# A change to a kernel

A Trainium2 kernel in raw Bass. Each change is traced through the code before it is run; then its result is given, and at the end why.

## The inputs

From the reference program:

~~~python
kernel_name = 'mk_xattn_seq_d2_seqx_r4_8b08bb'
~~~

The reference program's inputs, by name, type and shape:

~~~text
x: float32 [8, 112, 512]
ctx_2048: float32 [8, 375, 512]
mask_BxS2_bf1: bool [8, 375]
L0_xattn_ln1_w: float32 [512]
L0_xattn_ln1_b: float32 [512]
L0_xattn_q_w: float32 [512, 512]
L0_xattn_q_b: float32 [512]
L0_xattn_k_w: float32 [512, 512]
L0_xattn_k_b: float32 [512]
L0_xattn_v_w: float32 [512, 512]
L0_xattn_v_b: float32 [512]
L0_xattn_cproj_w: float32 [512, 512]
L0_xattn_cproj_b: float32 [512]
L0_xattn_ln2_w: float32 [512]
L0_xattn_ln2_b: float32 [512]
L0_xattn_fc_w: float32 [512, 2048]
L0_xattn_fc_b: float32 [2048]
L0_xattn_proj_w: float32 [2048, 512]
L0_xattn_proj_b: float32 [512]
L1_xattn_ln1_scale: float32 [512]
L1_xattn_ln1_offset: float32 [512]
L1_xattn_wq1: float32 [512, 2048]
L1_xattn_bq1: float32 [2048]
L1_xattn_wk1: float32 [512, 2048]
L1_xattn_bk1: float32 [2048]
L1_xattn_wv1: float32 [512, 2048]
L1_xattn_bv1: float32 [2048]
L1_xattn_wo1: float32 [2048, 512]
L1_xattn_bo1: float32 [512]
L1_xattn_bias_k1: float32 [1, 1, 16, 128]
L1_xattn_bias_v1: float32 [1, 1, 16, 128]
L1_xattn_ln2_scale: float32 [512]
L1_xattn_ln2_offset: float32 [512]
L1_xattn_wq2: float32 [512, 2048]
L1_xattn_bq2: float32 [2048]
L1_xattn_wk2: float32 [512, 2048]
L1_xattn_bk2: float32 [2048]
L1_xattn_wv2: float32 [512, 2048]
L1_xattn_bv2: float32 [2048]
L1_xattn_wo2: float32 [2048, 512]
L1_xattn_bo2: float32 [512]
L1_xattn_bias_k2: float32 [1, 1, 16, 128]
L1_xattn_bias_v2: float32 [1, 1, 16, 128]
L1_xattn_ln_mlp_scale: float32 [512]
L1_xattn_ln_mlp_offset: float32 [512]
L1_xattn_w_fc1: float32 [512, 2048]
L1_xattn_b_fc1: float32 [2048]
L1_xattn_w_fc2: float32 [2048, 512]
L1_xattn_b_fc2: float32 [512]
~~~

## The kernel

This version passes the check below. Parts that the changes do not touch are left out, as marked.

~~~python
from contextlib import ExitStack
import concourse.bass as bass
from concourse import mybir
F32 = mybir.dt.float32
F32R = mybir.dt.float32r
U8 = mybir.dt.uint8
ACT = mybir.ActivationFunctionType
ALU = mybir.AluOpType
AX_X = mybir.AxisListType.X
ds = bass.ds
P = 128
NB = 8
# ... lines 13 to 15 left out
D = 512
DT = D // P
# ... lines 18 to 24 left out
NT = 4
# ... lines 26 to 45 left out
BANDS = 4
# ... lines 47 to 86 left out
        self.batch = att.batch0 + blocks * NB + self.b
# ... lines 88 to 98 left out
        self.block_b = B_V0 if att.layer == 0 else B_L1 + 2 + PER_LAYER * a + group
# ... lines 100 to 130 left out
ATT0 = Attention(0, SUB0, 0, 0, 0)
ATT1 = Attention(1, 1, NB * NT, NB * NT * SUB0, NB)
def wait(eng, sem, value):
    if isinstance(value, int) and value <= 0:
        return
    eng.wait_ge(sem, value)
def build(nc, x_in, ctx_in, kd_in_all, mask_in, blocks_a, blocks_b, vec_a, vec_b, value_rows, value_bias_rows, row_bias, eye, out):
    q_scr = nc.dram_tensor("q_scratch", [GROUPS, NT, P, NB * P], F32).ap()
    o_scr = nc.dram_tensor("o_scratch", [GROUPS, NB, P, NT * LQ], F32).ap()
    ctx_scr = nc.dram_tensor("context", [NB, P, DT * KW], F32).ap()
    kd_scr = nc.dram_tensor("context_by_key_halves", [NB, DT, P, 2 * 3 * P], F32).ap()
    turned_scr = nc.dram_tensor("turned_probabilities", [2, P, BLOCKS * P], F32).ap()
    pex_scr = nc.dram_tensor("extra_probability", [2 * GROUPS, NB, NT * P], F32).ap()
    with ExitStack() as ctx:
        def sb(name, shape, dt=F32):
            return ctx.enter_context(nc.sbuf_tensor(name, shape, dt))
        def sem(name):
            return ctx.enter_context(nc.semaphore(name))
# ... lines 149 to 174 left out
        w_raw = [sb(f"w_raw_{s}", [P, DT, D]) for s in "ab"]
# ... lines 176 to 206 left out
        ps_y = [ps_k, ps_v, *ps_o]
        ps_c = [ps_v, ps_o[1]]
        ps_s0, ps_t0, ps_o0 = [*ps_s, ps_t[1], ps_o[1]], ps_t[0], ps_o[0]
        vecs_in, mask_in_sem = sem("vecs_in"), sem("mask_in")
        x_in_sem = [sem(f"x_in{i}") for i in range(2)]
        ctx_in_sem = [sem(f"ctx_in{i}") for i in range(2)]
# ... lines 213 to 218 stand in the diff
            sem("ln_" + n) for n in ("stat", "agg", "std", "rstd", "xhat", "turn", "act", "hi", "lo"))
        bias_in, bias_add = sem("bias_in"), sem("bias_add")
        q_mm, q_act, q_hi, q_lo = (sem("q_" + n) for n in ("mm", "act", "hi", "lo"))
        q_out = [sem(f"q_out{i}") for i in range(4)]
        q_in = [sem(f"q_in{i}") for i in range(2)]
        cs_hi, cs_lo = sem("cs_hi"), sem("cs_lo")
        k_mm, k_hi, k_lo, k_extra = sem("k_mm"), sem("k_hi"), sem("k_lo"), sem("k_extra")
        v_mm, v_ev = sem("v_mm"), sem("v_ev")
        ctx_out = sem("ctx_out")
        kd_in, kd_out, ct_in, turned_in, extra_out = (
            [sem(f"{n}{i}") for i in range(2)] for n in ("kd_in", "kd_out", "ct_in", "turned_in", "extra_out"))
        ck_in = [sem(f"ck_in{d}") for d in range(DT)]
        block_turn, blocks_out, t_hi = sem("block_turn"), sem("blocks_out"), sem("t_hi")
        last_turn, last_hi, last_lo = sem("last_turn"), sem("last_hi"), sem("last_lo")
        kd_hi, kd_lo = sem("kd_hi"), sem("kd_lo")
        t_lo, c_mm, c_hi, c_lo = sem("t_lo"), sem("c_mm"), sem("c_hi"), sem("c_lo")
        early_hi, early_lo = sem("early_hi"), sem("early_lo")
        extra_ev, extra_in, z_term, z_mm, z_ev = (
            sem(n) for n in ("extra_ev", "extra_in", "z_term", "z_mm", "z_ev"))
        z_out = [sem(f"z_out{i}") for i in range(2)]
        s_mm, s_max, s_exp, s_rcp, s_norm = (sem("s_" + n) for n in ("mm", "max", "exp", "rcp", "norm"))
        key_masked = sem("key_masked")
        t_mm, t_ev, av_mm = sem("t_mm"), sem("t_ev"), sem("av_mm")
        o_ev, o_lo = sem("o_ev"), sem("o_lo")
        p_in = [sem(f"p_in{i}") for i in range(len(OUT_CHUNKS))]
        p_hi, p_lo = sem("p_hi"), sem("p_lo")
        y_mm, x_add = sem("y_mm"), sem("x_add")
        h_mm, h_act, h_hi, h_lo = (sem("h_" + n) for n in ("mm", "act", "hi", "lo"))
        stored = sem("stored")
        act_waited, dve_waited, pool_waited, sp_waited = (sem(n + "_waited") for n in ("act", "dve", "pool", "sp"))
        block = ctx.enter_context(nc.Block())
        def schedule(eng, ln, contexts, query, attend_first, attend, project, mlp):
            ln(0, 0)
            contexts(ATT0, 0)
# ... lines 253 to 260 left out
            for a in range(0, 2):
                ln(2 + a, 5 * RT + 4 * RT * a)
                contexts(ATT1, a)
                for half in range(GROUPS // 2):
                    for slot, first in ((0, A_L1), (1, B_L1)):
# ... lines 266 to 268 left out
                        query(1, a, group, slot, PER_LAYER * a + half + first, 1 + 4 * a + group,
# ... lines 270 to 281 left out
        def pair_of(att, a, group, p, one_batch, final=False):
            for parity in range(2):
                one_batch(Place(att, a, group, p, parity, final))
        def batches_first(eng, prologue, one_batch):
            prologue(Place(ATT0, 0, 0, 0, 0))
            pair_of(ATT0, 0, 0, 0, one_batch)
            for p in range(1, PAIRS - 1):
                pair_of(ATT0, 0, 0, p, one_batch)
# ... lines 290 to 380 left out
        def has_pending(e):
            return not (isinstance(e, int) and e == 0)
        def pending(e):
            if isinstance(e, int) and e == 1:
# ... lines 385 to 420 left out
        def later_rows(norm):
            if norm is None:
                return {}
            if isinstance(norm, int) and norm == 0:
                return {0: (4,), 1: (5, 6)}
            return {0: (5,), 1: (6,)}
        def exists(slot, n):
            return not isinstance(n, int) or n < (N_A, N_B)[slot]
        def cols(att):
            return col_b if att.layer else col_a
        @block.sync
        def _(sp):
            def load_block(slot, n, columns=range(NT)):
                if not exists(slot, n):
# ... lines 435 to 441 stand in the diff
                wait(sp, bias_add, RT * e)
                sp.dma_start(bias_row[:], row_bias[ds(e, 1), :].partition_broadcast(P)).then_inc(bias_in, 16)
                sp.sem_inc(sp_waited, 1)
                if isinstance(e, int) and e == 1:
                    load_block(0, A_M0 + 1, [3])
                if isinstance(e, int) and e in (1, 4):
# ... lines 448 to 451 left out
            def load_context(place):
                wait(sp, cs_lo, DT * (place.batch - 1))
# ... lines 454 to 461 left out
            def load_by_key(place, d):
                wait(sp, c_mm, NT * (place.visit - 1) + d + 1)
                sp.sem_inc(sp_waited, 1)
                sp.dma_start(ckd[:, d, :].bitcast(F32), kd_scr[place.b, d]).then_inc(ck_in[d], 16)
            def contexts(att, a):
# ... lines 467 to 474 left out
                for parity in range(2):
                    load_whole(Place(att, a, 0, 0, parity))
                for d in range(DT):
                    load_by_key(Place(att, a, 0, 0, 0), d)
            def query(layer, a, group, slot, n, step, norm=None, between=None, pieces=range(2 * NT)):
                for i in pieces:
# ... lines 481 to 487 left out
                    if not layer and i == 4:
                        for j in range(4):
                            sp.wait_ge(q_out[j], 16)
                        load_q(Place(ATT0, 0, 0, 0, 0))
# ... lines 492 to 495 left out
            def load_q(place):
                wait(sp, s_mm, place.att.units_before(place.tile - NT))
                n = P if place.att.layer else LQ
                src = q_scr[place.group, :, :, place.b * n:(place.b + 1) * n].rearrange("t p r -> p t r")
                dst = q_by_layer[place.att.layer][place.parity][1].bitcast(F32).rearrange("p (t r) -> p t r", t=NT)
                sp.dma_start(dst, src).then_inc(q_in[place.parity], 16)
# ... lines 502 to 517 left out
            def land(group, a, part=range(len(OUT_CHUNKS))):
                for i in range(2):
                    sp.wait_ge(z_out[i], 16 * 2 * QUADS * (GROUPS * a + group + 1))
                for c in part:
# ... lines 522 to 524 left out
                    src = o_scr[group, b0:b0 + nb].rearrange("b p f -> p b f")
                    sp.sem_inc(sp_waited, 1)
                    sp.dma_start(landing(c).rearrange("p (b f) -> p b f", b=nb), src).then_inc(p_in[c], 16)
            def attend(a):
# ... lines 529 to 539 left out
                def load_extra(place):
                    first = place.quarter - 2
                    for i in range(2):
                        sp.wait_ge(extra_out[i], 16 * (place.pairs + first))
                    wait(sp, z_term, NT * place.quads)
                    sp.sem_inc(sp_waited, 1)
                    src = pex_scr[ds(place.block, 1), ds(place.b - 2 + first, 2)].rearrange("o b f -> o (b f)")
                    sp.dma_start(extra[:, 2 * first * NT * P:(2 * first + 2) * NT * P],
                                 src.partition_broadcast(P)).then_inc(extra_in, 16)
# ... lines 549 to 552 left out
                def load_turned(place):
                    sp.wait_ge(blocks_out, 16 * turned_batches(place) + 16)
                    wait(sp, c_mm, NT * (place.visit - 1))
                    sp.sem_inc(sp_waited, 1)
                    src = turned_scr[place.parity].rearrange("(i a) (s f) -> s a i f", i=BANDS, s=4)
                    for s in range(4):
                        rows = slice(SQUARE * s, SQUARE * (s + 1))
                        dst = pt[place.parity][1][rows, :].bitcast(F32).rearrange("a (i f) -> a i f", i=BANDS)
                        sp.dma_start(dst, src[s]).then_inc(turned_in[place.parity], 16)
# ... lines 562 to 576 left out
                def one_batch(place):
                    for t in range(NT):
# ... lines 579 to 602 left out
                        if place.fetches is not None:
                            load_block(place.fetches, (place.block_a, place.block_b)[place.fetches] + 1, [t])
# ... lines 605 to 614 left out
            def load_by_key_raw(fg):
                for parity in range(2):
                    src = kd_in_all[ds(2 * fg + parity, 1)].rearrange("o p f -> (o p) f")
                    sp.dma_start(ctx_raw[parity][:], src).then_inc(kd_in[parity], 16)
# ... lines 619 to 629 left out
            def mlp(m, fg, e, x0, norm=None, before=None):
                na, nb = mlp_block(m, fg)
                if m == 0:
                    for parity in range(2):
                        sp.wait_ge(kd_lo, 6 * fg + 3 * parity + 3)
                        sp.sem_inc(sp_waited, 1)
                        for s in range(2):
                            dst = kd_scr[2 * fg + parity, :, :, 3 * P * s:3 * P * (s + 1)].rearrange("d p f -> p d f")
                            src = pt[parity][s][:].bitcast(F32).rearrange("p (d f) -> p d f", d=DT)
                            sp.dma_start(dst, src).then_inc(kd_out[parity], 16)
                    if not (isinstance(fg, int) and fg == 3):
# ... lines 641 to 644 left out
                if isinstance(fg, int) and m == 1 and fg == 3:
                    for r in range(RT):
                        sp.wait_ge(x_add, x0 + r + 1)
                        sp.dma_start(out[r * P:(r + 1) * P, :], x[:, r, :]).then_inc(stored, 16)
                    sp.wait_ge(stored, 16 * RT)
            def load_x(i):
                r0, r1 = X_PARTS[i]
                src = x_in[r0 * P:r1 * P, :].rearrange("(r p) d -> p r d", p=P)
                sp.dma_start(x[:, r0:r1, :], src).then_inc(x_in_sem[i], 16)
# ... lines 654 to 660 stand in the diff
            sp.dma_start(prob[0][0:N_CA, 0:P], vec_a).then_inc(vecs_in, 16)
            sp.dma_start(prob[0][:, P:2 * P], vec_b).then_inc(vecs_in, 16)
            sp.dma_start(prob[0][0:32, 2 * P:3 * P], value_rows).then_inc(vecs_in, 16)
            sp.dma_start(prob[0][0:32, 3 * P:4 * P], value_bias_rows).then_inc(vecs_in, 16)
            load_x(0)
            load_first_block(0)
            load_x(1)
            load_context(Place(ATT0, 0, 0, 0, 1))
# ... lines 669 to 671 left out
        def _(pool):
            def split_lo(slot, n, subs=range(NT)):
                if not exists(slot, n):
                    return
                for s in subs:
                    pool.wait_ge(w_hi[slot], 4 * n + s + 1)
                    part = slice(s * P, (s + 1) * P)
                    pool.tensor_tensor(w[slot][1][:, :, part], w_raw[slot][:, :, part], w[slot][0][:, :, part],
# ... lines 680 to 685 stand in the diff
                        add_bias(r)
                    pool.wait_ge(ln_xhat, RT)
                    for r in range(4, RT):
                        add_bias(r)
                    context_lo(Place(ATT0, 0, 0, 0, 1))
                    return
                pool.wait_ge(ln_lo, RT * e + RT)
                split_lo(*pending(e)[0:2])
# ... lines 694 to 698 left out
            def context_lo(place):
                pool.wait_ge(cs_hi, place.batch + 1)
                for c in range(DT):
                    part = slice(c * KW, (c + 1) * KW)
                    pool.tensor_tensor(cs[place.parity][1][:, part], ctx_raw[place.parity][:, part],
                                       cs[place.parity][0][:, part], ALU.subtract).then_inc(cs_lo, 1)
            def whole_lo(place):
                pool.wait_ge(cs_hi, place.batch + 1)
                hi, lo = cs[place.parity]
                for c in range(DT):
                    part = slice(c * KW, (c + 1) * KW)
                    pool.tensor_tensor(lo[:, part], lo[:, part].bitcast(F32), hi[:, part], ALU.subtract).then_inc(cs_lo, 1)
# ... lines 711 to 716 left out
            def attend(a):
                def extra_key(place, t):
                    col = 16 * place.a + NT * place.group + t
                    wait(pool, s_mm, ATT1.units_before(place.tile + t - 1))
# ... lines 721 to 723 left out
                def turned_lo(place):
                    pool.wait_ge(t_hi, turned_batches(place) + 1)
                    for j in range(3):
                        hi, lo = (key_tile(s, place, j) for s in range(2))
                        pool.tensor_tensor(lo, lo.bitcast(F32), hi, ALU.subtract).then_inc(t_lo, 1)
# ... lines 729 to 733 left out
                def one_batch(place):
                    for t in range(NT):
# ... lines 736 to 742 left out
                        if place.split_column(t) is not None:
                            split_lo(0, place.block_a + 1, [place.split_column(t)])
                        split_lo(1, place.block_b, place.split_own(t))
                def epilogue(place):
                    split_lo(1, place.block_b + 1)
                batches(pool, a, prologue, one_batch, epilogue)
            def project(layer, a, group, slot, n, step, x0, norm=None):
                if layer and group + 1 < GROUPS:
                    split_lo(slot, n + 1)
            def mlp(m, fg, e, x0, norm=None, before=None):
                na, nb = mlp_block(m, fg)
                for part in range(6 if m == 0 else 0):
# ... lines 755 to 758 left out
                    pool.tensor_tensor(lo, raw, hi, ALU.subtract).then_inc(kd_lo, 1)
                split_lo(0, na + 1)
                if norm is None:
                    split_lo(1, nb + 1)
            pool.wait_ge(vec_split, 2)
            schedule(pool, ln, skip, skip, attend_first, attend, project, mlp)
        @block.scalar
        def _(act):
# ... lines 767 to 773 stand in the diff
                    act.activation(w[slot][0][:, :, s * P:(s + 1) * P], w_raw[slot][:, :, s * P:(s + 1) * P],
                                   ACT.Identity).then_inc(w_hi[slot], 1)
            def deviation(e, r):
                act.wait_ge(ln_agg, RT * e + r + 1)
                if isinstance(e, int) and (e, r) == (0, 0):
                    act.wait_ge(warm, 1)
                act.sem_inc(act_waited, 1)
                act.activation(std[:, r:r + 1], mean_var[:, r, 1:2], ACT.Sqrt, bias=eps_column[:, 0:1]).then_inc(ln_std, 1)
            def scaled(e, r):
                act.wait_ge(ln_turn, RT * e + r + 1)
                wait(act, ln_lo, RT * e + r - 1)
                act.sem_inc(act_waited, 1)
                for c in range(DT):
                    last = act.activation(o[r % 2][:, c * P:(c + 1) * P], ps_t[r % 2][:, c * P:(c + 1) * P], ACT.Identity,
                                          bias=col_a[:, ds(C_LN + 8 * e + 4 + c, 1)],
                                          scale=col_a[:, ds(C_LN + 8 * e + c, 1)])
                last.then_inc(ln_act, 1)
            def split_pending(e, subs):
                slot, n, products = pending(e)
# ... lines 793 to 812 stand in the diff
                    deviation(0, 6)
            def query(layer, a, group, slot, n, step, norm=None, between=None, pieces=range(2 * NT)):
                scale = float((HD1 if layer else HD0) ** -0.5)
                for i in pieces:
                    t, half = i % NT, i // NT
                    col = (N_CB1 * a + C_BQ1 if layer else C_BQ0) + NT * group + t
                    act.wait_ge(q_mm, 8 * step + i + 1)
# ... lines 820 to 822 left out
                    wait(act, q_out[place], 16 * (stores_before(place, layer, a, group) + (i // 2 if between else half)))
# ... lines 824 to 828 left out
                    act.activation(row, bank, ACT.Identity, scale=scale,
                                   bias=(col_b if layer else col_a)[:, ds(col, 1)]).then_inc(q_act, 1)
                    for row in later_rows(norm).get(i, ()):
                        scaled(norm, row)
                    if norm is not None and layer and i == 3:
                        split_pending(norm, range(4))
                    if half:
                        split_hi(slot, n + 1, [t], lambda s: (q_mm, 8 * step + NT + s + 1))
                    if between:
                        between(i)
                    if layer and group == GROUPS - 2 and i in (4, 6):
                        whole_hi(Place(ATT1, a, 0, 0, i // 2 - 2))
            def whole_hi(place):
                act.wait_ge(ct_in[place.parity], 16 * place.pairs + 16)
                hi, lo = (part[:, 0:DT * KW] for part in cs[place.parity])
                act.activation(hi, lo.bitcast(F32), ACT.Identity).then_inc(cs_hi, 1)
            def value_out(place, i):
                n = KEY_TILES[i][1]
                act.wait_ge(v_mm, 3 * place.batch + i + 1)
                wait(act, av_mm, place.tile - NT)
                act.activation(v[place.parity][0:n, i, :], ps_v[0:n, :], ACT.Identity).then_inc(v_ev, 1)
            def split_q(place):
                act.wait_ge(q_in[place.parity], 16 * place.same_parity + 16)
                halves = q_by_layer[place.att.layer][place.parity]
                act.activation(halves[0], halves[1].bitcast(F32), ACT.Identity).then_inc(q_hi, 1)
            def attend_first():
                def key_hi(place, t):
                    tile = place.tile + t
                    act.wait_ge(k_mm, tile + 1)
                    wait(act, s_mm, ATT0.units_before(tile - 1))
                    act.sem_inc(act_waited, 1)
                    act.activation(k[t % 2][0][:], key_bank(place, t)[:, 0:KW], ACT.Identity,
                                   bias=col_a[:, C_BK0 + t:C_BK0 + t + 1]).then_inc(k_hi, 1)
                def turned(place, t, j):
                    act.wait_ge(t_mm, place.unit + SUB0 * t + j + 1)
                    wait(act, av_mm, place.tile + t)
                    act.activation(prob_t[j][:], turn_bank(place, t, j)[:, 0:3 * LQ], ACT.Identity).then_inc(t_ev, 1)
# ... lines 866 to 870 left out
                def output_hi(place, t):
                    act.wait_ge(av_mm, place.tile + t + 1)
                    act.activation(act_t[0][:, t, ds(place.b * LQ, LQ)], ps_o0[:, 0:LQ], ACT.Identity,
                                   bias=col_a[:, C_BV0 + t:C_BV0 + t + 1]).then_inc(o_ev, 1)
                def prologue(place):
# ... lines 876 to 878 left out
                    for j in range(SUB0):
                        exp(place, 0, j)
                        if j == 0:
                            value_out(place.next(), 0)
# ... lines 883 to 967 left out
            def attend(a):
                def key_hi(place, t):
                    tile = place.tile + t
                    act.wait_ge(k_mm, tile + 1)
                    wait(act, s_mm, ATT1.units_before(tile - 1))
# ... lines 973 to 975 left out
                def turned_hi(place):
                    act.wait_ge(turned_in[place.parity], 64 * turned_of_parity(place) + 64)
                    act.activation(pt[place.parity][0][:], pt[place.parity][1][:].bitcast(F32),
                                   ACT.Identity).then_inc(t_hi, 1)
                def last_turned_hi(place, t):
# ... lines 981 to 983 left out
                    act.activation(last_place(0, place, t), last_turned(t), ACT.Identity).then_inc(last_hi, 1)
                def sum_hi(place, d):
# ... lines 986 to 988 left out
                    act.activation(sums[0][:, d, place.quarter * HALF:(place.quarter + 1) * HALF], ps_c[d % 2][:, 0:HALF],
                                   ACT.Identity).then_inc(c_hi, 1)
                def extra_term(place, t):
# ... lines 992 to 994 left out
                    wait(act, z_ev, NT * place.quads + t)
# ... lines 996 to 1057 left out
                def epilogue(place):
# ... lines 1059 to 1061 left out
                    act.activation(first_outputs_early(early[0]), landing(0).rearrange("p (b t r) -> p b t r", t=NT, r=LQ),
                                   ACT.Identity).then_inc(early_hi, 1)
# ... lines 1064 to 1070 left out
            def outputs_hi(a, group, *free):
                for c in range(len(OUT_CHUNKS)):
                    act.wait_ge(p_in[c], 16 * (GROUPS * a + group + 1))
                    act.wait_ge(*free[min(c, len(free) - 1)])
                    act.activation(chunk_place(0, group, c), landed_chunk(group, c), ACT.Identity).then_inc(p_hi, 1)
# ... lines 1076 to 1096 left out
            def mlp(m, fg, e, x0, norm=None, before=None):
                na, nb = mlp_block(m, fg)
                def by_key_hi(fg, part):
                    parity, cols = part // 3, slice(part % 3 * D, (part % 3 + 1) * D)
                    if part % 3 == 0:
                        act.wait_ge(kd_in[parity], 16 * fg + 16)
                        wait(act, kd_out[parity], 32 * fg)
                    raw = ctx_raw[parity][:, cols].rearrange("p (d n) -> p d n", d=DT)
                    act.activation(by_key_place(parity, part % 3, 0), raw, ACT.Identity).then_inc(kd_hi, 1)
                for c, (r0, nr) in enumerate(MLP_CHUNKS):
                    for f in range(4):
# ... lines 1108 to 1110 left out
                        wait(act, h_lo, u - 1)
# ... lines 1112 to 1142 left out
        def _(dve):
            def split_lo(slot, n, subs):
                if not exists(slot, n):
                    return
                for s in subs:
                    dve.wait_ge(w_hi[slot], 4 * n + s + 1)
                    part = slice(s * P, (s + 1) * P)
                    dve.tensor_tensor(w[slot][1][:, :, part], w_raw[slot][:, :, part], w[slot][0][:, :, part],
                                      ALU.subtract).then_inc(w_lo[slot], 1)
# ... lines 1152 to 1157 left out
            def measure(e, r):
                if isinstance(e, int) and e:
# ... lines 1160 to 1165 left out
            def normalized(e, r):
                dve.wait_ge(ln_rstd, RT * e + r + 1)
                wait(dve, ln_turn, RT * e + r - 1)
                if isinstance(e, int) and e == 1:
# ... lines 1170 to 1173 left out
                dve.tensor_scalar(row_place(e, r), x[:, r, :], mean_var[:, r, 0:1], rstd[:, r:r + 1],
                                  ALU.subtract, ALU.mult).then_inc(ln_xhat, 1)
            def halves(e, r):
# ... lines 1177 to 1180 left out
                dve.tensor_tensor(act_t[1][:, :, r * P:(r + 1) * P], z, act_t[0][:, :, r * P:(r + 1) * P],
                                  ALU.subtract).then_inc(ln_lo, 1)
            def columns():
                dve.wait_ge(vec_t, 1)
                dve.wait_ge(cleared, 2)
                dve.tensor_scalar(col_a[:, 0:NT], ps_t[0][:, 0:NT], float(HD0 ** -0.5), None, ALU.mult).then_inc(vec_ev, 1)
                dve.tensor_copy(col_a[:, NT:N_CA], ps_t[0][:, NT:N_CA]).then_inc(vec_ev, 1)
                by_layer = [t.rearrange("p (a c) -> p a c", a=2) for t in (col_b[:], ps_t[1][:, 0:P])]
                dve.tensor_scalar(by_layer[0][:, :, 0:16], by_layer[1][:, :, 0:16], float(HD1 ** -0.5), None,
                                  ALU.mult).then_inc(vec_ev, 1)
                dve.tensor_copy(by_layer[0][:, :, 16:N_CB1], by_layer[1][:, :, 16:N_CB1]).then_inc(vec_ev, 1)
                dve.wait_ge(vec_ev, 4)
# ... lines 1193 to 1195 left out
                dve.tensor_tensor(extra[1], by_layer[0][:, :, C_XK1:N_CB1], extra[0], ALU.subtract).then_inc(vec_split, 1)
                dve.wait_ge(vecs_in, 16 * 5)
                dve.tensor_tensor(key_add[0:32, 0:P], prob[0][0:32, 2 * P:3 * P], prob[0][0:32, 3 * P:4 * P],
                                  ALU.subtract).then_inc(xv_diff, 1)
            def ln(e, x0):
                if isinstance(e, int) and e == 0:
                    first = Place(ATT0, 0, 0, 0, 0)
                    def scale_rows(rows):
                        for r in rows:
                            reciprocal_deviation(0, r)
                            normalized(0, r)
                    def measure_rows(rows):
                        for r in rows:
                            statistics(0, r)
                        for r in rows:
# ... lines 1211 to 1217 stand in the diff
                    scale_rows((0, 1))
                    measure_rows((2, 3))
# ... lines 1220 to 1226 stand in the diff
                    dve.tensor_copy(extra_delta[:], ps_s[0][:, 0:32]).then_inc(vec_ev, 1)
                    dve.wait_ge(x_in_sem[1], 16)
                    measure_rows((4, 5))
                    scale_rows((4, 5))
                    measure_rows((6,))
                    scale_rows((6,))
# ... lines 1233 to 1235 left out
                elif not (isinstance(e, int) and e in (1, 4)):
                    halves(e, RT - 1)
            def query(layer, a, group, slot, n, step, norm=None, between=None, pieces=range(2 * NT)):
                for t in (i - NT for i in pieces if i >= NT):
                    if between:
                        between(t)
                    if layer or t < NT - 1:
                        split_lo(slot, n + 1, [t])
# ... lines 1244 to 1246 left out
            def first_context_lo(place):
                dve.wait_ge(cs_hi, place.batch + 1)
                for c in range(DT):
                    part = slice(c * KW, (c + 1) * KW)
                    dve.tensor_tensor(cs[place.parity][1][:, part], ctx_raw[place.parity][:, part],
                                      cs[place.parity][0][:, part], ALU.subtract).then_inc(cs_lo, 1)
            def contexts(att, a):
                if not att.layer:
                    context_hi(Place(att, a, 0, 0, 1))
            def split_q(place):
                dve.wait_ge(q_hi, place.batch + 1)
                hi, lo = q_by_layer[place.att.layer][place.parity]
                dve.tensor_tensor(lo, lo.bitcast(F32), hi, ALU.subtract).then_inc(q_lo, 1)
# ... lines 1260 to 1266 left out
            def attend_first():
                def key_lo(place, t):
                    dve.wait_ge(k_hi, place.tile + t + 1)
                    dve.scalar_tensor_tensor(out=k[t % 2][1][:], in0=key_bank(place, t)[:, 0:KW], scalar=col_a[:, C_BK0 + t:C_BK0 + t + 1],
                                             in1=k[t % 2][0][:], op0=ALU.add, op1=ALU.subtract).then_inc(k_lo, 1)
                def mask_keys(place):
                    dve.tensor_scalar(key_add[:], mask_u8[:, ds(place.b * LK, LK)], -1.0, LARGEST,
                                      ALU.add, ALU.mult).then_inc(key_masked, 1)
                    dve.wait_ge(key_masked, place.batch + 1)
                def masked_maximum(place, t, j):
# ... lines 1277 to 1280 left out
                    wait(dve, t_mm, unit - SUB0 + 1)
# ... lines 1282 to 1287 left out
                def output_lo(place, t):
                    rows = ds(place.b * LQ, LQ)
                    dve.wait_ge(o_ev, place.tile + t + 1)
                    dve.scalar_tensor_tensor(out=act_t[1][:, t, rows], in0=ps_o0[:, 0:LQ],
                                             scalar=col_a[:, C_BV0 + t:C_BV0 + t + 1], in1=act_t[0][:, t, rows],
                                             op0=ALU.add, op1=ALU.subtract).then_inc(o_lo, 1)
# ... lines 1294 to 1316 left out
                def one_batch(place):
                    for t in range(NT):
                        following = place.key(t + 1)
                        for j in range(SUB0):
# ... lines 1321 to 1334 left out
                            if (t, j) == (2, 0) and place.after(2):
                                wait(dve, k_mm, place.after(2).tile - NT)
# ... lines 1337 to 1353 left out
            def attend(a):
                def key_lo(place, t):
                    dve.wait_ge(k_hi, place.tile + t + 1)
                    dve.scalar_tensor_tensor(out=k[t % 2][1][:, 0:LK], in0=key_bank(place, t)[:, 0:LK],
                                             scalar=col_b[:, ds(place.column((C_BK0, C_BK1), t), 1)],
                                             in1=k[t % 2][0][:, 0:LK], op0=ALU.add, op1=ALU.subtract).then_inc(k_lo, 1)
# ... lines 1360 to 1363 left out
                def normalized_1(place, t):
# ... lines 1365 to 1374 left out
                    if t == 0:
                        wait(dve, blocks_out, 16 * (turned_batches(place) - (place.head and place.parity)))
                    dve.transpose(image(place).rearrange("p (s j t e) -> p t j s e", s=4, j=3, t=NT)[:, t],
                                  prob[buf][:, 0:BLOCKS * SQUARE].rearrange("p (j s e) -> p j s e", j=3, s=4)).then_inc(block_turn, 1)
                def last_turned_lo(place, t):
                    dve.wait_ge(last_hi, NT * a + t + 1)
                    dve.tensor_tensor(last_place(1, place, t), last_turned(t), last_place(0, place, t),
                                      ALU.subtract).then_inc(last_lo, 1)
                def sum_lo(place, d):
                    cols = slice(place.quarter * HALF, (place.quarter + 1) * HALF)
                    dve.wait_ge(c_hi, NT * place.visit + d + 1)
                    dve.tensor_tensor(sums[1][:, d, cols], ps_c[d % 2][:, 0:HALF], sums[0][:, d, cols],
                                      ALU.subtract).then_inc(c_lo, 1)
                def output(place, t):
                    dve.wait_ge(z_mm, NT * place.quads + t + 1)
                    dve.wait_ge(z_term, NT * place.quads + t + 1)
                    wait(dve, z_out[t % 2], 16 * (2 * place.quads + t // 2))
# ... lines 1392 to 1449 left out
            def outputs_lo(a, group, c):
                dve.wait_ge(p_hi, 3 * (GROUPS * a + group) + c + 1)
                dve.tensor_tensor(chunk_place(1, group, c), landed_chunk(group, c), chunk_place(0, group, c),
                                  ALU.subtract).then_inc(p_lo, 1)
            def add_y(r, e, x0, bank=None):
                dve.wait_ge(y_mm, x0 + r + 1)
                dve.wait_ge(bias_add, RT * e + r + 1)
                wait(dve, x_add, x0 + r + 1 - RT)
# ... lines 1458 to 1509 left out
            def mlp(m, fg, e, x0, norm=None, before=None):
                na, nb = mlp_block(m, fg)
                def hidden(c):
                    r0, nr = MLP_CHUNKS[c]
                    wait(dve, y_mm, x0)
                    for f in range(4):
# ... lines 1516 to 1520 left out
                        dve.tensor_tensor(lo, prob[f % 2][:, 0:nr], hi, ALU.subtract).then_inc(h_lo, 1)
# ... lines 1522 to 1560 left out
        def _(pe):
# ... lines 1562 to 1566 left out
            def turn_row(e, r):
                pe.wait_ge(ln_xhat, RT * e + r + 1)
                wait(pe, ln_act, RT * e + r - 1)
                if isinstance(e, int) and e == 0:
                    pe.wait_ge(vec_ev, 4)
# ... lines 1572 to 1574 left out
            def ln(e, x0):
                if isinstance(e, int) and e == 0:
                    first = Place(ATT0, 0, 0, 0, 0)
                    value(first, 0)
# ... lines 1579 to 1582 left out
                    value(first, 1)
                    turn_row(0, 2)
                    turn_row(0, 3)
                    value(first, 2)
# ... lines 1587 to 1593 left out
            def last_piece(place, t):
                if LAST_PIECE_PARTS[t][0] == 0:
                    pe.wait_ge(w_lo[1], 4 * (PER_LAYER * place.a + 1 + B_L1) + NT)
                    pe.wait_ge(q_act, 8 * 4 * (place.a + 1) + 5)
                query_products(1, 1, query_bank(7, skip), 3, 1, LAST_PIECE_PARTS[t])
            def query(layer, a, group, slot, n, step, norm=None, between=None, pieces=range(2 * NT)):
                for i in pieces:
# ... lines 1601 to 1603 left out
                    pe.wait_ge(w_lo[slot], 4 * n + t + 1)
                    wait(pe, q_act, 8 * step + i - (2 if between else 3))
# ... lines 1606 to 1612 left out
            def context_ready(place):
                pe.wait_ge(cs_hi, place.batch + 1)
                if not place.att.layer:
                    pe.wait_ge(cs_lo, DT * place.batch + DT)
            def key(place, t, part=(0, DT)):
                if part[0] == 0:
                    if t == 0:
                        context_ready(place)
                    pe.wait_ge(w_lo[0], 4 * place.block_a + t + 1)
                    if two_key_banks(place, t) and not place.att.layer:
                        pe.wait_ge(q_act, 7)
                    wait(pe, k_lo, place.tile + t - (1 if two_key_banks(place, t) else 0))
                for c in range(*part):
                    if t == 0 and place.att.layer:
                        pe.wait_ge(cs_lo, DT * place.batch + c + 1)
                    last = product(key_bank(place, t)[:, 0:KW],
                                   [w[0][s][:, c, t * P:(t + 1) * P] for s in range(2)],
                                   [cs[place.parity][s][:, c * KW:(c + 1) * KW] for s in range(2)],
                                   c == 0, c == DT - 1)
                if part[1] == DT:
                    last.then_inc(k_mm, 1)
            def value(place, i, start=0, end=DT):
# ... lines 1635 to 1644 stand in the diff
                if end == DT:
                    last.then_inc(v_mm, 1)
            def first_row(r, part=(0, NT)):
                if part[0] == 0:
                    pe.wait_ge(w_lo[1], 4 * B_O0 + 4)
                    pe.wait_ge(o_lo, NT * -(-(r + 1) * P // LQ))
# ... lines 1651 to 1663 left out
            def attend_first():
                def score_quad(place, t):
                    pe.wait_ge(k_lo, place.tile + t + 1)
                    if t == 0:
                        pe.wait_ge(q_lo, place.batch + 1)
                    wait(pe, s_max, place.unit + SUB0 * t)
# ... lines 1670 to 1676 left out
                def turn(place, t, j):
                    unit = place.unit + SUB0 * t + j
                    pe.wait_ge(s_norm, unit + 1)
                    if place.final and (t, j) == (0, 1):
                        pe.wait_ge(v_ev, 3 * place.batch + 3)
                    else:
                        wait(pe, t_ev, unit - 1 if place.final and t == 0 and j else unit)
# ... lines 1684 to 1687 left out
                def weighted(place, t):
                    if t == 0:
                        pe.wait_ge(v_ev, 3 * place.batch + 3)
                    wait(pe, o_lo, place.tile + t)
# ... lines 1692 to 1722 left out
            def attend(a):
                def scores(place, t):
# ... lines 1725 to 1727 left out
                    wait(pe, s_exp, unit - 1)
# ... lines 1729 to 1751 left out
                def head_output(place, t):
                    pe.wait_ge(w_lo[1], 4 * place.block_b + t + 1)
                    wait(pe, z_ev, NT * place.quads + max(t - 1, 0))
# ... lines 1755 to 1760 left out
                def prologue(place):
                    def between(i):
# ... lines 1763 to 1766 left out
                        if i == 4:
                            pe.wait_ge(q_lo, place.batch + 1)
# ... lines 1769 to 1772 left out
                def one_batch(place):
                    for t in range(NT):
                        for head in heads(place, t)[0:1]:
                            head_output(quad_before(place), head)
                        if t == 2 and not place.final:
                            pe.wait_ge(q_lo, place.batch + 2)
# ... lines 1779 to 1800 left out
            def bank_read(r, x0):
                before = r - 4 if r >= 4 else (r + 4 if r + 4 < RT else r) - RT
                wait(pe, x_add, x0 + before + 1)
# ... lines 1804 to 1809 left out
            def project(layer, a, group, slot, n, step, x0, norm=None):
# ... lines 1811 to 1819 left out
                pe.wait_ge(w_lo[slot], 4 * n + 4)
# ... lines 1821 to 1921 left out
~~~

## The check

Each version is built for the chip and then run in the instruction-level simulator with its race detector on. The run must end, and the outputs must be finite and agree with the reference within bounds. A version can fail by a data race, a semaphore race, a deadlock, NaN or inf, wrong values, a read of memory that it has not written, or a refusal by the build. The simulator fills memory that was never written with NaN and refuses most reads of bytes that still belong to an earlier tile.

## Change 1, to the kernel above

~~~diff
--- before.py
+++ after.py
@@ -213,6 +213,7 @@
         vec_t, vec_ev, vec_split, xv_diff = (sem(n) for n in ("vec_t", "vec_ev", "vec_split", "xv_diff"))
         cleared, warm = sem("cleared"), sem("warm")
         w_in = [sem(f"w_in_{s}") for s in "ab"]
+        w_first = [sem(f"w_first{c}") for c in range(DT)]
         w_hi = [sem(f"w_hi_{s}") for s in "ab"]
         w_lo = [sem(f"w_lo_{s}") for s in "ab"]
         ln_stat, ln_agg, ln_std, ln_rstd, ln_xhat, ln_turn, ln_act, ln_hi, ln_lo = (
@@ -435,7 +436,8 @@
                     return
                 src = (blocks_a, blocks_b)[slot][ds(n, 1)].rearrange("o p (k n) -> (o p) k n", k=DT)
                 for t in columns:
-                    wait(sp, w_lo[slot], 4 * (n - 1) + t + 1)
+                    first = isinstance(n, int) and (slot, n) == (1, 1)
+                    wait(sp, w_lo[slot], 4 if first else 4 * (n - 1) + t + 1)
                     part = slice(t * P, (t + 1) * P)
                     sp.dma_start(w_raw[slot][:, :, part], src[:, :, part]).then_inc(w_in[slot], 16)
             def ln(e, x0):
@@ -654,7 +656,7 @@
             def load_first_block(slot):
                 src = (blocks_a, blocks_b)[slot][0].rearrange("p (k n) -> p k n", k=DT)
                 for c in range(DT):
-                    sp.dma_start(w_raw[slot][:, c, :], src[:, c, :]).then_inc(w_in[slot], 16)
+                    sp.dma_start(w_raw[slot][:, c, :], src[:, c, :]).then_inc(w_first[c] if slot else w_in[0], 16)
             load_context(Place(ATT0, 0, 0, 0, 0))
             load_first_block(1)
             sp.dma_start(ident[:], eye).then_inc(vecs_in, 16)
@@ -680,6 +682,7 @@
                                        ALU.subtract).then_inc(w_lo[slot], 1)
             def ln(e, x0):
                 if isinstance(e, int) and e == 0:
+                    split_lo(0, 0)
                     pool.wait_ge(bias_in, 16)
                     pool.wait_ge(ln_lo, 4)
                     for r in range(4):
@@ -767,7 +770,7 @@
             def split_hi(slot, n, subs, free):
                 if not exists(slot, n) or not subs:
                     return
-                act.wait_ge(w_in[slot], 16 * NT * (n + 1))
+                act.wait_ge(w_in[slot], 16 * NT * (n + 1 - slot))
                 for s in subs:
                     if free:
                         act.wait_ge(*free(s))
@@ -793,20 +796,22 @@
                 split_hi(slot, n, subs, lambda s: (y_mm, products))
             def ln(e, x0):
                 if isinstance(e, int) and e == 0:
-                    split_hi(1, 0, range(4), None)
+                    for c in range(DT):
+                        act.wait_ge(w_first[c], 16)
+                        act.activation(w[1][0][:, c, :], w_raw[1][:, c, :], ACT.Identity).then_inc(w_hi[1], 1)
+                    value_out(Place(ATT0, 0, 0, 0, 0), 0)
                     deviation(0, 0)
                     deviation(0, 1)
                     split_hi(0, 0, (0, 1), None)
+                    act.wait_ge(vec_ev, 4)
+                    scaled(0, 0)
                     deviation(0, 2)
                     deviation(0, 3)
-                    value_out(Place(ATT0, 0, 0, 0, 0), 0)
-                    act.wait_ge(vec_ev, 4)
-                    scaled(0, 0)
                     scaled(0, 1)
-                    split_hi(0, 0, (2, 3), None)
                     value_out(Place(ATT0, 0, 0, 0, 0), 1)
                     scaled(0, 2)
                     scaled(0, 3)
+                    split_hi(0, 0, (2, 3), None)
                     value_out(Place(ATT0, 0, 0, 0, 0), 2)
                     deviation(0, 4)
                     deviation(0, 5)
@@ -1211,7 +1216,10 @@
                             mean_variance(0, r)
                     context_hi(first)
                     first_context_lo(first)
-                    split_lo(1, 0, range(4))
+                    for c in range(DT):
+                        dve.wait_ge(w_hi[1], c + 1)
+                        dve.tensor_tensor(w[1][1][:, c, :], w_raw[1][:, c, :], w[1][0][:, c, :],
+                                          ALU.subtract).then_inc(w_lo[1], 1)
                     columns()
                     dve.wait_ge(x_in_sem[0], 16)
                     measure_rows((0, 1))
@@ -1220,7 +1228,6 @@
                     scale_rows((2, 3))
                     halves(0, 0)
                     halves(0, 1)
-                    split_lo(0, 0, range(4))
                     halves(0, 2)
                     halves(0, 3)
                     dve.wait_ge(vec_t, 2)
@@ -1635,10 +1642,13 @@
                 if start == 0:
                     if i == 0:
                         context_ready(place)
-                        pe.wait_ge(w_lo[1], 4 * place.block_b + 4)
+                        if place.batch:
+                            pe.wait_ge(w_lo[1], 4 * place.block_b + 4)
                     wait(pe, v_ev, 3 * place.batch + i)
                 k0, n = KEY_TILES[i]
                 for c in range(start, end):
+                    if place.batch == 0 and i == 0:
+                        pe.wait_ge(w_lo[1], c + 1)
                     last = product(ps_v[0:n, :],
                                    [cs[place.parity][s][:, c * KW + k0:c * KW + k0 + n] for s in range(2)],
                                    [w[1][s][:, c, :] for s in range(2)], c == 0, c == DT - 1)
~~~

### Trace

**Step 1, the hunks in order.**
- New `w_first[0..3]`, four semaphores.
- `load_block`: for `(slot, n) == (1, 1)` the wait on `w_lo[1]` becomes 4 for every column.
- `load_first_block`: slot 1 row c increments `w_first[c]`; slot 0 keeps `w_in[0]`.
- Pool `ln(0)`: `split_lo(0, 0)` is put first; it writes `w[0][1]` and increments `w_lo[0]`.
- ACT `split_hi`: the threshold becomes `16 * NT * (n + 1 - slot)`.
- ACT `ln(0)`: block 0 of slot 1 is split by row c. `value_out(...,0)` and `scaled(0, 0)` move earlier, and `split_hi(0,0,(2,3))` moves after `scaled(0, 3)`.
- DVE `ln(0)`: the low parts of `w[1]` are made by row, and `split_lo(0, 0, range(4))` is removed.
- PE `value`: batch 0, tile 0 waits `w_lo[1] >= c + 1` per row.

**Step 2, semaphore space.** The printed list sums to about 110 semaphores (`p_in` taken as three). Four more is below the 256 on the core, of which some are reserved. The names `w_first0..3` collide with no printed name.

**Step 3, counts of `w_in`.** Slot 1, block 0 now adds nothing to `w_in[1]`. Block 1 adds 4 × 16 = 64 and its `split_hi` waits 64·(1+1−1) = 64. Block 2 reaches 128 and waits 128. Slot 0 waits 64·(n+1) as before: block 0 waits 64 and four row DMAs give 64. The first wait on each block is for the full total of everything issued so far, so no partial DMA count can satisfy it. Each `w_first[c]` has one DMA and a wait for its full 16.

**Step 4, the row chain for `w[1]`.** For c = 0: SP writes `w_raw[1][:,0,:]`; ACT waits `w_first[0] >= 16`, writes `w[1][0][:,0,:]`, and `w_hi[1]` becomes 1. DVE waits 1, writes `w[1][1][:,0,:]`, and `w_lo[1]` becomes 1. PE waits `c + 1` = 1 and reads both halves of row 0. The ACT write reaches PE through DVE's wait. For c = 3 all values are 4. Each semaphore has a single incrementing engine in this phase, so value c+1 names row c. The operands are SBUF `[P, D]` slices, legal on ACT and DVE.

**Step 5, does any other reader still take a `w_lo[1]` value of 1 to 3 as a column?** The reload of slot 1 by block 1 is the candidate: by its own wait alone, column 0 could have been overwritten at value 1, with rows 1 to 3 unread. The line `wait(sp, w_lo[slot], 4 if first else ...)` covers it. Block 2 waits 4·1+t+1 = 5..8, which count block 1's columns again. `value` for tiles 1 and 2 of batch 0 follows tile 0 on PE, which has already waited for 4. Later batches use `if place.batch:` and wait 4·`block_b`+4. Whether a layer-1 place with a non-integer batch reaches `value` cannot be seen; the layer-0 callers printed use Python loops.

**Step 6, two engines on `w_lo[0]`.** Pool now makes increments 1..4 and DVE makes the block 1 ones. Could a DVE increment come first? DVE waits `w_hi[0] >= 4+t+1`; ACT makes that after `w_in[0] >= 128`, which includes the column 3 load that waited `w_lo[0] >= 4`. All four Pool increments therefore precede. Within Pool each core takes its share in order and an instruction completes only when all eight have finished, so the increments come in order. Pool's reads follow `pool.wait_ge(w_hi[slot], 4 * n + s + 1)`, and ACT reached that only after `w_in[0] >= 64`.

**Step 7, does the earlier `value_out(0)` block ACT for ever?** It needs `v_mm >= 1`. PE needs `cs_hi` 1, `cs_lo` 4 and `w_lo[1]` 1..4. DVE makes these in `context_hi`, `first_context_lo` and the row loop, before `columns()`, and needs from ACT only `w_hi[1]`, all four of which ACT issued before `value_out`. Its `av_mm` wait has a non-positive value and disappears. No dependence returns to `deviation`. ACT no longer reaches this write after `ln_agg`; whether `v[0]` has any earlier writer lies in unprinted lines, and no printed line shows one.

**Step 8, the remaining ACT order.** `deviation(0,0)` and `(0,1)` take `ln_agg` 1 and 2 from `measure_rows((0, 1))`. `split_hi(0,0,(0,1))` needs only the DMAs. `vec_ev` 4 comes from `columns()`, earlier on DVE. `scaled(0,0)` needs `ln_turn` 1, hence `ln_xhat` 1 from `scale_rows((0, 1))`, which needs only `ln_std` 1. DVE then measures rows 2 and 3, so `deviation(0,2)` and `(0,3)` proceed and `scale_rows((2, 3))` gets `ln_std`. Its `normalized(0,2)` and `(0,3)` wait `ln_turn` 1 and 2, which are available without row 2. `scaled(0,1)` needs `ln_turn` 2.

**Step 9, rows 2 and 3.** `value_out(1)` needs `v_mm` 2, and PE's `value(first, 1)` needs `v_ev` 1. `scaled(0,2)` needs `ln_turn` 3 (`ln_xhat` 3, `ln_act` 1) and `ln_lo` 1 from `halves(0, 0)`. `scaled(0,3)` needs `ln_turn` 4 and `ln_lo` 2. `halves(0,0)` and `(0,1)` need rows already scaled. Then `split_hi(0,0,(2,3))` runs and `value_out(2)` follows PE's `value(first, 2)`. `o[r % 2]` reuse keeps its `ln_lo` wait and the `ps_t` bank keeps its `ln_act` wait, so the moves drop no guard.

**Step 10, the Pool placement.** Pool starts after `vec_split` 2, made in `columns()`, which does not need the new Pool split. It then holds for `w_hi[0]` 3 and 4, after `scaled(0,3)`. Could something before that point need Pool's later work or `w_lo[0]` 4? On DVE, the printed path to `halves(0,1)` needs neither. On PE, `turn_row(0,2)` and `(0,3)` wait only `ln_xhat`, `ln_act` and `vec_ev`. PE's lines 1579 to 1582 are left out and are not guessed at. Pool's bias adds still follow `pool.wait_ge(ln_lo, 4)`, so `x` rows 0 to 3 are not altered early.

**Step 11, waits lost with the removed DVE split.** DVE loses waits on `w_hi[0]` 1..4. The printed `halves` calls use `act_t` and `o`, guarded by `ln_act`. Later `split_lo(slot, n + 1)` calls have their own `w_hi` waits, and PE's query waits `w_lo[slot]`. No printed DVE access depended on the removed waits.

**Step 12, forecast.** The arithmetic is the same subtraction and copy over the same elements, and the product order is unchanged. The riskiest new access is the reload of `w_raw[1]` under row-wise splitting, closed by the wait for 4. Next is PE's row-wise read, closed by `pe.wait_ge(w_lo[1], c + 1)`. No fault follows from the printed lines, so the check should be met; the remaining doubt is an unprinted ordering that relied on ACT's or DVE's old sequence.

Verdict before the run: it passes the check (chance of passing: 87 in 100).

### Result

The version passed the check. It also gave the right result on a Trainium2 chip.

## Why change 1 passed

A near version failed with a semaphore race:

~~~text
SemaphoreRace: Activation (I-5142) waits for semaphore $113 w_in_b >= 16, which can be met by SP (I-54) (incremented it to 16) and also by SP (I-57) (incremented it to 64): on hardware the wait may pass after either.
~~~

From that version to this one:

~~~diff
--- before.py
+++ after.py
@@ -214,4 +214,5 @@
         cleared, warm = sem("cleared"), sem("warm")
         w_in = [sem(f"w_in_{s}") for s in "ab"]
+        w_first = [sem(f"w_first{c}") for c in range(DT)]
         w_hi = [sem(f"w_hi_{s}") for s in "ab"]
         w_lo = [sem(f"w_lo_{s}") for s in "ab"]
@@ -656,5 +657,5 @@
                 src = (blocks_a, blocks_b)[slot][0].rearrange("p (k n) -> p k n", k=DT)
                 for c in range(DT):
-                    sp.dma_start(w_raw[slot][:, c, :], src[:, c, :]).then_inc(w_in[slot], 16)
+                    sp.dma_start(w_raw[slot][:, c, :], src[:, c, :]).then_inc(w_first[c] if slot else w_in[0], 16)
             load_context(Place(ATT0, 0, 0, 0, 0))
             load_first_block(1)
@@ -770,5 +771,5 @@
                 if not exists(slot, n) or not subs:
                     return
-                act.wait_ge(w_in[slot], 16 * NT * (n + 1))
+                act.wait_ge(w_in[slot], 16 * NT * (n + 1 - slot))
                 for s in subs:
                     if free:
@@ -797,5 +798,5 @@
                 if isinstance(e, int) and e == 0:
                     for c in range(DT):
-                        act.wait_ge(w_in[1], 16 * (c + 1))
+                        act.wait_ge(w_first[c], 16)
                         act.activation(w[1][0][:, c, :], w_raw[1][:, c, :], ACT.Identity).then_inc(w_hi[1], 1)
                     value_out(Place(ATT0, 0, 0, 0, 0), 0)
~~~

The easiest place to break is the row-wise start of slot 1. `load_first_block(1)` issues four row DMAs with no wait between them, and ACT now reads row c as soon as that row is reported.

In the near version all four rows incremented `w_in[1]`, and ACT waited `16 * (c + 1)`. The message shows that wait at 16. It can be met by I-54, which "incremented it to 16", or by I-57, which "incremented it to 64". These are likely the row 0 and row 3 DMAs. The count therefore does not name a row.

The DMA page of the Trainium skill gives the same rule: up to 16 engines finish independently, so two DMAs in flight on one semaphore can fill each other's count. It asks for one semaphore per in-flight slot.

Here `.then_inc(w_first[c] if slot else w_in[0], 16)` and `act.wait_ge(w_first[c], 16)` give each row its own full count. `16 * NT * (n + 1 - slot)` then removes block 0 from slot 1's total: 64 for block 1, 128 for block 2. Slot 0 keeps its shared semaphore safely because its wait is for all 64.

The reload of `w_raw[1]` is held by `4 if first else 4 * (n - 1) + t + 1`, since values 1 to 3 now count rows.

The trace in hindsight. The forecast was right. Step 3 decided it: `w_in` waits are full totals (64, 128), and each `w_first[c]` has one DMA and a wait for 16. Steps 4 and 5 add the row chain and the reload wait of 4.

Step 2's 110 semaphores holds with `p_in` as three. Steps 8 and 9 recount correctly: `ln_turn` 1 and 2 for rows 2 and 3, then `ln_turn` 3 and 4 with `ln_lo` 1 and 2.

Steps 5, 7 and 10 rested partly on left-out lines: non-integer batches reaching `value`, an earlier writer of `v[0]`, and PE's order. Step 6 assumed the unprinted layer-0 slots. The pass settles these for the simulator's check; the chip run shows only a right result there.

To carry over. When a wait for a whole group of concurrent DMAs is split into waits per piece, check that each piece has its own semaphore and that later cumulative thresholds drop the moved increments. Also check that a reload by columns does not trust early counts that now stand for rows.
